# A change to a kernel

A Trainium2 kernel in raw Bass. Each change is traced through the code before it is run; then its result is given, and at the end why.

## The inputs

From the reference program:

~~~python
kernel_name = 'mk_gnn_preln_d1_gnn_r32_d9c630'
~~~

The reference program's inputs, by name, type and shape:

~~~text
x: float32 [500, 256]
src: int32 [16500]
dst: int32 [16500]
edge_attr_128: float32 [16500, 128]
edge_weight: float32 [16500]
L0_gnn_w1: float32 [256, 64]
L0_gnn_b1: float32 [64]
L0_gnn_kw1: float32 [128, 32]
L0_gnn_kb1: float32 [32]
L0_gnn_kw2: float32 [32, 4160]
L0_gnn_kb2: float32 [4160]
L0_gnn_w2: float32 [64, 256]
L0_gnn_b2: float32 [256]
L0_gnn_g_in: float32 [256]
L0_gnn_be_in: float32 [256]
L0_gnn_m_in: float32 [256]
L0_gnn_v_in: float32 [256]
L0_gnn_g_msg: float32 [64]
L0_gnn_be_msg: float32 [64]
L0_gnn_m_msg: float32 [64]
L0_gnn_v_msg: float32 [64]
L0_gnn_g_upd: float32 [64]
L0_gnn_be_upd: float32 [64]
L0_gnn_m_upd: float32 [64]
L0_gnn_v_upd: float32 [64]
L0_gnn_g_out: float32 [256]
L0_gnn_be_out: float32 [256]
L0_gnn_m_out: float32 [256]
L0_gnn_v_out: float32 [256]
~~~

## The kernel

This version passes the check below. Parts that the changes do not touch are left out, as marked.

~~~python
import concourse.bass as bass
from concourse import mybir
from contextlib import ExitStack
N, D, E, H, KH, DE = 500, 256, 16500, 64, 32, 128
P = 128
TILES = -(-E // P)
QT = 4
HT = QT // 2
GQ = 4
GT = QT * GQ
GROUPS = TILES // GT
assert TILES == GROUPS * GT + 1
FQUADS = GROUPS * GQ
QUADS = FQUADS + 1
PAIRS = 2 * FQUADS + 1
HALVES = 4
# ... lines 17 to 29 stand in the diff
    fp32, bf16, fp16, i32, u32 = (mybir.dt.float32, mybir.dt.bfloat16, mybir.dt.float16, mybir.dt.int32,
                                  mybir.dt.uint32)
    ALU = mybir.AluOpType
    ACT = mybir.ActivationFunctionType
    AX = mybir.AxisListType
    ds = bass.ds
    table = nc.dram_tensor("m_table", (2 * N, P), fp32).ap()
    with ExitStack() as ctx:
        def sb(name, shape, dt=fp32):
            return ctx.enter_context(nc.sbuf_tensor(name, shape, dt))
        def pb(name, shape, dt=fp32):
            return ctx.enter_context(nc.psum_tensor(name, shape, dt))
        def sem(name):
            return ctx.enter_context(nc.semaphore(name))
        xs = sb("xs", [NP, 2, 2, D])
        srcb = sb("srcb", [P, FQUADS * HT * P], fp16)
        srce = sb("srce", [P, TILES], i32)
        dste = sb("dste", [P, TILES], i32)
        tile_i = sb("tile_i", [P, TILES], i32)
        we = sb("we", [P, TILES])
        ea = sb("ea", [P, LEAD + 1, GT * P])
        ea_last = sb("ea_last", [P, P])
        w1s = sb("w1s", [P, 2, H])
        kw1s = sb("kw1s", [P, KH])
        kbd = sb("kbd", [P, CA, P])
        w2s = sb("w2s", [P, D])
# ... lines 56 to 62 stand in the diff
        sd = sb("sd", [P, 4])
        rs = sb("rs", [P, 4])
        nt = sb("nt", [P, 4])
        scl = sb("scl", [P, 4])
        bia = sb("bia", [P, 4])
        varo = sb("varo", [P, D])
        sdo = sb("sdo", [P, D])
        rso = sb("rso", [P, D])
        nto = sb("nto", [P, D])
        w2e = sb("w2e", [P, D])
        xb = sb("xb", [NP, 2, 2, D])
        st = sb("st", [NP, NC, 6])
        mv = sb("mv", [NP, NC, 2])
        lv = sb("lv", [NP, NC])
        lsd = sb("lsd", [NP, NC])
        lrs = sb("lrs", [NP, NC])
        lnt = sb("lnt", [NP, NC])
        lnb = sb("lnb", [NP, NC])
        h = sb("h", [NP, NC, D])
        lit = sb("lit", [P, 2, N])
        mt = sb("mt", [H, N])
        m3 = sb("m3", [NP, NC, 3, H], bf16)
        mrem = sb("mrem", [NP, NC, H])
        mrem2 = sb("mrem2", [NP, NC, H])
        mtab = sb("mtab", [NP, NC, 2, P])
        nid = sb("nid", [P, NC])
        par_i = sb("par_i", [P, TILES], i32)
        tpar_i = sb("tpar_i", [P, TILES], i32)
        par = sb("par", [P, TILES, 2])
        src2 = sb("src2", [P, TILES], i32)
        base = sb("base", [P, TILES])
        half_f = sb("half_f", [1, TILES + 3])
        half_i = sb("half_i", [1, TILES + 3], i32)
        rel = sb("rel", [P, TILES])
        off = sb("off", [P, TILES])
        off2 = sb("off2", [P, TILES])
# ... lines 99 to 129 stand in the diff
        h_ready = sem("h_ready")
        hT_ready = sem("hT_ready")
        li_ready = sem("li_ready")
        z_ready = sem("z_ready")
        mt_ready = sem("mt_ready")
        mT_ready = sem("mT_ready")
        m3_ready = sem("m3_ready")
        mtab_ready = sem("mtab_ready")
        table_sent = sem("table_sent")
        consts_ready = sem("consts_ready")
        bad_ready = sem("bad_ready")
        badsum_ready = sem("badsum_ready")
# ... lines 142 to 147 stand in the diff
        onehot_ready = sem("onehot_ready")
        front_done = sem("front_done")
        sm_ready = sem("sm_ready")
        rhs_ready = sem("rhs_ready")
        back_done = sem("back_done")
        prod_ready = sem("prod_ready")
        added = sem("added")
        sweep_done = sem("sweep_done")
        u_done = sem("u_done")
        updt_ready = sem("updt_ready")
        rows_ready = sem("rows_ready")
        w2e_ready = sem("w2e_ready")
        out_mm = sem("out_mm")
# ... lines 161 to 166 stand in the diff
            missed = eng.value_load(flag[0:1, 0:1], min_val=0, max_val=P)
            with eng.If(missed > 0):
                with eng.Fori(1, SWEEPS + 1) as s:
                    eng.wait_ge(sweep_done, s)
                    sweep(s)
                eng.wait_ge(sweep_done, SWEEPS + 1)
            eng.end_ifs()
# ... lines 174 to 200 stand in the diff
                sp.wait_ge(out_ready, 2 * c + 2)
                sp.dma_start(rows_of[:, c], outs[:, c]).then_inc(out_sent, 16)
# ... lines 203 to 232 stand in the diff
                            out=sg[:, slot, t, :], out_offset=None, in_=table,
                            in_offset=bass.IndirectOffsetOnAxis(ap=gfix[:, slot, t:t + 1].bitcast(u32), axis=0)
                        ).then_inc(gathered[slot], 16)
# ... lines 236 to 254 stand in the diff
                    gather(q)
                group(0, first=True)
                with pool.Fori(1, GROUPS - 1) as g:
                    group(g)
                group(GROUPS - 1, last=True)
# ... lines 260 to 272 stand in the diff
            act.wait_ge(scales_ready, 1)
            for c in range(NC):
                nc.scalar.activation(h[:, c, :], xs[:, c // 2, c % 2, :], ACT.Relu, scale=lrs[:, c:c + 1],
                                     bias=lnb[:, c:c + 1]).then_inc(h_ready, 1)
            act.wait_ge(scales_ready, 2)
            act.wait_ge(hT_ready, 1)
            for a in range(2):
                nc.scalar.activation(lit[:, a, :], pf[:, a, 0:N], ACT.Relu, scale=scl[:, a:a + 1],
                                     bias=bia[:, a:a + 1]).then_inc(li_ready, 1)
            act.wait_ge(z_ready, 1)
            nc.scalar.activation(mt[:], pa[0:H, 0, 0:N], ACT.Relu, scale=scl[0:H, 2:3],
                                 bias=bia[0:H, 2:3]).then_inc(mt_ready, 1)
# ... lines 285 to 294 stand in the diff
                        act.wait_ge(back_done, p0 + 2 * (qi - 1))
                    for t in range(HT):
                        for b in range(2):
                            ins = nc.scalar.activation(sm[:, pq, t, b, :], pf[:, pq, t * H:(t + 1) * H], ACT.Copy,
                                                       scale=par[:, ds(tile + t, 1), b])
                    ins.then_inc(sm_ready, 1)
                def take_products(qi, q, h, tiles=HT, first=False):
                    act.wait_ge(back_done, p0 + 2 * qi + (h + 1))
# ... lines 303 to 321 stand in the diff
            sweeps(act, sweep)
            act.wait_ge(u_done, 1)
            nc.scalar.activation(updt[:], pr[:, 0, 0:N // 2], ACT.Relu, scale=scl[:, 3:4],
                                 bias=bia[:, 3:4]).then_inc(updt_ready, 1)
        @block.vector
        def _(dve):
            done = [0]
            def step(ins):
                done[0] += 1
                ins.then_inc(dv, 1)
                dve.wait_ge(dv, done[0])
            def inverse_root(r, s, v, t):
                step(nc.vector.reciprocal(r, s))
                step(nc.vector.tensor_tensor(t, r, r, ALU.mult))
# ... lines 336 to 341 stand in the diff
            step(ins)
            for c in range(NC):
                ins = nc.vector.bn_aggr(mv[:, c, :], st[:, c, :])
            step(ins)
            step(nc.vector.tensor_scalar_add(lv[:], mv[:, :, 1], LN_EPS))
            dve.wait_ge(ld["cols"], 16)
            nc.vector.tensor_scalar_add(var[:], colp[:, 12:16], BN_EPS).then_inc(stats_ready, 1)
            dve.wait_ge(roots_ready, 1)
            dve.wait_ge(stats_ready, 1)
            inverse_root(lrs[:], lsd[:], lv[:], lnt[:])
            step(nc.vector.tensor_tensor(lnb[:], mv[:, :, 0], lrs[:], ALU.mult))
            nc.vector.tensor_scalar_mul(lnb[:], lnb[:], -1.0).then_inc(scales_ready, 1)
            inverse_root(rs[:], sd[:], var[:], nt[:])
            step(nc.vector.tensor_tensor(scl[:], colp[:, 0:4], rs[:], ALU.mult))
            step(nc.vector.tensor_copy(nt[:], colp[:, 8:12]))
            step(nc.vector.tensor_tensor(nt[:, 2:3], colp[:, 10:11], colp[:, 16:17], ALU.subtract))
            step(nc.vector.tensor_tensor(nt[:], nt[:], scl[:], ALU.mult))
            nc.vector.tensor_tensor(bia[:], colp[:, 4:8], nt[:], ALU.subtract).then_inc(scales_ready, 1)
# ... lines 360 to 370 stand in the diff
            step(nc.vector.tensor_copy(par[:, :, 1], par_i[:]))
            nc.vector.tensor_scalar(par[:, :, 0], par[:, :, 1], -1.0, 1.0, ALU.mult, ALU.add)
            nc.vector.tensor_scalar_mul(src2[:], srce[:], 2.0)
            step(nc.vector.tensor_single_scalar(tpar_i[:], tile_i[:], 1, op=ALU.bitwise_and))
            step(nc.vector.tensor_tensor(base[:], tile_i[:], tpar_i[:], ALU.subtract))
            step(nc.vector.tensor_scalar_mul(half_f[:, 0:TILES], base[0:1, :], 0.5))
            step(nc.vector.tensor_copy(half_i[:], half_f[:]))
            step(nc.vector.tensor_tensor(rel[:], dste[:], base[:], ALU.subtract))
            def slot_weights():
                for a in range(HALVES):
                    for b in range(2):
                        ins = nc.vector.scalar_tensor_tensor(out=wsel[:, :, b, a], in0=rel[:],
                                                             scalar=float(2 * a + b), in1=we[:],
                                                             op0=ALU.is_equal, op1=ALU.mult)
                return ins
            def half_weights():
                return nc.vector.tensor_tensor(wa[:], wsel[:, :, 0, :], wsel[:, :, 1, :], ALU.add)
            step(slot_weights())
            half_weights().then_inc(index_ready, 1)
            step(nc.vector.tensor_scalar_add(off[:], rel[:], -MID))
# ... lines 391 to 406 stand in the diff
            nc.vector.tensor_copy(mtab[:, :, 1, H:P], mp).then_inc(mtab_ready, 1)
            step(nc.vector.tensor_copy(m3[:, :, 0, :], mp))
            step(nc.vector.tensor_tensor(mrem[:], mp, m3[:, :, 0, :], ALU.subtract))
            step(nc.vector.tensor_copy(m3[:, :, 1, :], mrem[:]))
# ... lines 411 to 421 stand in the diff
            dve.wait_ge(cleared, 1)
            def sweep(s):
                f0, q0, p0, a0 = s * FQUADS, s * QUADS, s * PAIRS, s * TILES
                first_sweep = isinstance(s, int)
                def one_hot(qi, slot, chunks=range(NC), first=False):
                    if chunks[0] == 0 and not first:
                        dve.wait_ge(front_done, f0 + (qi - 3))
                    for c in chunks:
                        ins = nc.vector.tensor_scalar(oh[:, slot, c, :], srcb[0:NP, ds(qi * (HT * P), HT * P)],
                                                      nid[0:NP, c:c + 1], None, ALU.is_equal)
                    if chunks[-1] == NC - 1:
                        ins.then_inc(onehot_ready, 1)
                def outer(t0, qi, q, h, tiles=HT, first=False):
                    if h == 0:
                        dve.wait_ge(r_ready, q0 + (qi + 1))
                    if not first:
# ... lines 438 to 444 stand in the diff
                    dve.reg_load(regs[0:tiles], half_i[0:1, ds(t0, tiles)])
                    return [dve.snap(r, min_val=0, max_val=AW - HALVES) for r in regs[0:tiles]]
                def add(place, qi, q, t, first=False):
                    if t % HT == 0:
# ... lines 449 to 456 stand in the diff
                    for q in range(GQ):
                        qi, t0 = g * GQ + q, g * GT + q * QT
                        outers = 2 if not last or q < GQ - 2 else 1 if q == GQ - 2 else 0
                        one_hots = not last or q == 0
                        places = load_places(t0)
                        for t in range(QT):
                            add(places[t], qi, q, t, first and q == 0)
                            if t % HT == 0 and t // HT < outers:
                                outer(t0 + 2 * QT, qi + 2, q + 2, t // HT, HT if outers == 2 else 1)
# ... lines 466 to 472 stand in the diff
                    one_hot(q, q, first=True)
                for q in range(2):
                    for h in range(2):
# ... lines 476 to 482 stand in the diff
                    with dve.Fori(GROUPS - LEAD, GROUPS - 1) as g:
                        group(g)
                else:
                    with dve.Fori(1, GROUPS - 1) as g:
                        group(g)
                group(GROUPS - 1, last=True)
                add(load_places(TILES - 1, 1)[0], FQUADS, GQ, 0)
                dve.wait_ge(added, a0 + TILES)
            sweep(0)
            dve.sem_inc(sweep_done, 1)
            dve.wait_ge(flag_ready, 1)
            missed = dve.value_load(flag[0:1, 0:1], min_val=0, max_val=P)
            with dve.If(missed > 0):
                nc.vector.memset(am[:], 0.0)
                nc.vector.memset(base[:], float(-WIN))
                nc.vector.memset(half_f[:], float(-HALVES)).then_inc(win_step, 1)
                with dve.Fori(1, SWEEPS + 1) as s:
                    dve.wait_ge(sweep_done, s)
                    dve.wait_ge(win_step, s * 4 - 3)
                    nc.vector.tensor_scalar_add(half_f[:], half_f[:], float(HALVES))
                    nc.vector.tensor_scalar_add(base[:], base[:], float(WIN)).then_inc(win_step, 1)
# ... lines 504 to 512 left out
                    dve.sem_inc(sweep_done, 1)
            dve.end_ifs()
            dve.wait_ge(roots_ready, 2)
            inverse_root(rso[:], sdo[:], varo[:], nto[:])
            step(nc.vector.tensor_tensor(rso[:], rso[:], rowp[:, 0, :], ALU.mult))
            dve.wait_ge(ld["w2"], 32)
            nc.vector.tensor_tensor(w2e[:], w2s[:], rso[:], ALU.mult).then_inc(w2e_ready, 1)
            step(nc.vector.tensor_tensor(nto[:], rowp[:, 4, :], rowp[:, 2, :], ALU.subtract))
            step(nc.vector.tensor_tensor(nto[:], nto[:], rso[:], ALU.mult))
            step(nc.vector.tensor_tensor(nto[:], nto[:], rowp[:, 1, :], ALU.add))
            for c in range(NC):
                ins = nc.vector.tensor_tensor(xb[:, c // 2, c % 2, :], xs[:, c // 2, c % 2, :], nto[0:NP, :], ALU.add)
            step(ins)
            for c in range(NC):
                dve.wait_ge(out_mm, c + 1)
                nc.vector.tensor_tensor(outs[:, c // 2, c % 2, :], xb[:, c // 2, c % 2, :],
# ... lines 529 to 545 stand in the diff
                for a in range(2):
# ... lines 547 to 560 stand in the diff
                                          ident[0:H, 0:H])
            ins.then_inc(mT_ready, 1)
# ... lines 563 to 572 stand in the diff
                f0, q0, p0 = s * FQUADS, s * QUADS, s * PAIRS
                first_sweep = isinstance(s, int)
                def front(qi, slot, first=False):
                    pe.wait_ge(onehot_ready, f0 + (qi + 1))
                    if not first:
                        pe.wait_ge(sm_ready, f0 + (qi - 1))
                    pq = slot % 2
                    for t in range(HT):
                        for c in range(NC):
                            for part in range(3):
                                ins = nc.tensor.matmul(pf[:, pq, t * H:(t + 1) * H],
                                                       oh[:, slot, c, t * P:(t + 1) * P], m3[:, c, part, :],
                                                       start=c == 0 and part == 0, stop=c == NC - 1 and part == 2)
# ... lines 586 to 611 stand in the diff
                        if not (last and q == GQ - 1):
# ... lines 613 to 619 stand in the diff
                if first_sweep:
                    with pe.Fori(1, GROUPS - LEAD) as g:
                        group(g, edge=True)
                    with pe.Fori(GROUPS - LEAD, GROUPS - 1) as g:
                        group(g)
                else:
                    with pe.Fori(1, GROUPS - 1) as g:
                        group(g)
                group(GROUPS - 1, last=True)
# ... lines 629 to 638 stand in the diff
            pe.wait_ge(w2e_ready, 1)
            for c in range(2):
                for b in range(2):
                    nc.tensor.matmul(pa[0:NP, 2 * c + b, 0:D], updt[b * H:(b + 1) * H, c * NP:(c + 1) * NP],
                                     w2e[b * H:(b + 1) * H, :], start=True, stop=True).then_inc(out_mm, 1)
def kernel(x, src, dst, edge_attr_128, edge_weight, **params):
    import numpy as np
    import concourse.bacc as bacc
    from concourse import mybir as mb
    from concourse.bass_utils import run_bass_kernel_spmd
    p = {k[len("L0_gnn_"):]: np.asarray(v) for k, v in params.items()}
    src, dst, w = np.asarray(src), np.asarray(dst), np.asarray(edge_weight)
    pad = TILES * P - E
    src = np.concatenate([src, np.zeros(pad, src.dtype)])
    dst = np.concatenate([dst, np.repeat(dst[-1:], pad)])
    w = np.concatenate([w, np.zeros(pad, w.dtype)])
    kern = np.concatenate([p["kw2"], p["kb2"][None]]).reshape(C1, H + 1, H)
    wide = lambda v: np.concatenate([v, np.zeros(P - H, v.dtype)])
    twice = lambda v: np.concatenate([v, v])
    cols = [c for k in ("g", "be", "m", "v") for c in
            (p[k + "_in"][:P], p[k + "_in"][P:], wide(p[k + "_msg"]), twice(p[k + "_upd"]))] + [wide(p["b1"])]
    rows = [p[k + "_out"] for k in ("g", "be", "m", "v")] + [p["b2"], p["kb1"]]
    arrays = {
        "x": np.asarray(x),
        "src_row": src[:FQUADS * QT * P].reshape(FQUADS, 2, HT * P)[:, 1].reshape(1, -1),
        "src_col": src.reshape(TILES, P).T,
        "dst": dst.reshape(TILES, P).T,
        "tile_dst": dst[None, ::P],
        "w": w.reshape(TILES, P).T,
        "ea_t": np.concatenate([np.asarray(edge_attr_128), np.zeros((pad, DE), np.float32)]).T,
        "w1": p["w1"], "kw1": p["kw1"],
        "kmat": kern[:, 1:, :].transpose(2, 0, 1), "kmat0": kern[:, 0, :], "w2": p["w2"],
        "cols": np.stack(cols, axis=1), "rows": np.concatenate(rows)[None, :],
        "const": np.concatenate([np.eye(P), np.arange(P)[:, None]], axis=1).astype(np.float32),
# ... lines 673 to 676 left out
    args.append(nc.dram_tensor("out_x", (N, D), mb.dt.float32, kind="ExternalOutput").ap())
# ... lines 678 to 680 left out
~~~

## The check

Each version is built for the chip and then run in the instruction-level simulator with its race detector on. The run must end, and the outputs must be finite and agree with the reference within bounds. A version can fail by a data race, a semaphore race, a deadlock, NaN or inf, wrong values, a read of memory that it has not written, or a refusal by the build. The simulator fills memory that was never written with NaN and refuses most reads of bytes that still belong to an earlier tile. The race detector takes semaphore waits and drains, with what follows from them, as order. Queue order serves between TensorE's matmuls and transposes, except in the row-tile case below; on another engine it does not order a compute instruction's write after an earlier compute instruction's read, whatever the distance. It also counts as data races, when nothing orders them, two engines on one PSUM bank and 32-partition quadrant, reads included; two matmuls from different row tiles of one tiling mode into one bank and quadrant; and two Pool instructions in which different Q7 cores both read or both write the same 16 partitions, the cores being counted from each operand's start partition. A wait on an engine's compute instruction covers its earlier compute instructions. Most reads of SBUF or PSUM bytes last written under another tensor's name are refused, padding included.

## Change 1, to the kernel above

~~~diff
--- before.py
+++ after.py
@@ -17,13 +17,17 @@
 WIN = 2 * HALVES
 C1 = KH + 1
 RW = HALVES * C1
-TW = RW + 2 * HALVES
-CA = C1 + 2
+TW = RW + WIN
+ODD_B, MAIN, EVEN_B = 0, 2, C1 + 2
+CA = EVEN_B + 2
 AW = N // 2 + HALVES - 1
 NC, NP = 4, N // 4
 SWEEPS = -(-N // WIN)
-EARLY = 2
-LEAD = 3
+LEAD = 4
+BEFORE = LEAD + 1
+EDGE_STEPS = BEFORE + FQUADS - LEAD * GQ
+SRC_PARTS = (3 * GQ, 10, 10)
+assert sum(SRC_PARTS) == FQUADS
 BN_EPS = LN_EPS = 1e-5
 MID = (WIN - 1) / 2
 def gnn_kernel(nc, x, src_row, src_col, dst, tile_dst, w, ea_t, w1, kw1, kmat, kmat0, w2, cols, rows, const, out):
@@ -56,7 +60,6 @@
         colp = sb("colp", [P, 17])
         rowp = sb("rowp", [P, 5, D])
         kb1b = sb("kb1b", [P, KH])
-        kb1n = sb("kb1n", [P, KH])
         cst = sb("cst", [P, P + 1])
         ident, pcol = cst[:, 0:P], cst[:, P:P + 1]
         var = sb("var", [P, 4])
@@ -99,31 +102,34 @@
         worst = sb("worst", [P, 1])
         bad = sb("bad", [P, 1])
         ones = sb("ones", [P, 1])
+        root_of_one = sb("root_of_one", [P, 1])
         flag = sb("flag", [1, 1], i32)
         wsel = sb("wsel", [P, TILES, 2, HALVES])
         wa = sb("wa", [P, TILES, HALVES])
-        rsb = sb("rsb", [P, TILES, KH])
-        rq = sb("rq", [P, GQ, QT, C1])
+        rsb = sb("rsb", [P, TILES, C1])
+        rq = sb("rq", [P, GQ, QT, H])
         oh = sb("oh", [NP, GQ, NC, HT * P], bf16)
         sg = sb("sg", [P, GQ, HT, P])
         sm = sb("sm", [P, 2, HT, 2, H])
         gfix = sb("gfix", [P, GQ, HT], i32)
         rhs = sb("rhs", [P, 2, QT, C1, HALVES])
-        prod = sb("prod", [P, GQ, HT, TW])
+        prod = sb("prod", [P, GQ, HT * TW])
         am = sb("am", [P, CA, AW])
-        updt = sb("updt", [P, N // 2])
-        outs = sb("outs", [NP, 2, 2, D])
+        updt = lit[:, 0, 0:N // 2]
+        outs = h[:].rearrange("p (c b) d -> p c b d", b=2)
         pf = pb("pf", [P, 2, 512])
         pr = pb("pr", [P, 2, 512])
         pa = pb("pa", [P, 4, 512])
-        ld = {k: sem("ld_" + k) for k in ("x", "src0", "src1", "srce", "dst", "tile", "w", "w1", "kw1", "k", "w2",
+        ld = {k: sem("ld_" + k) for k in ("x", "src0", "src1", "src2", "srce", "dst", "tile", "w", "w1", "kw1", "k", "w2",
                                           "cols", "rows", "kb1", "cst", "ea_last")}
-        ea_pre = [sem(f"ea_pre{i}") for i in range(LEAD)]
+        ea_first = [sem(f"ea_first{i}") for i in range(GQ)]
+        ea_pre = [sem(f"ea_pre{i}") for i in range(1, LEAD)]
         ea_in = [sem(f"ea_in{i}") for i in range(GQ)]
         gathered = [sem(f"gathered{i}") for i in range(GQ)]
         dv = sem("dv")
         win_step = sem("win_step")
         cleared = sem("cleared")
+        ones_ready = sem("ones_ready")
         stats_ready = sem("stats_ready")
         roots_ready = sem("roots_ready")
         scales_ready = sem("scales_ready")
@@ -142,6 +148,7 @@
         flag_ready = sem("flag_ready")
         index_ready = sem("index_ready")
         index_fixed = sem("index_fixed")
+        gather_may_start = sem("gather_may_start")
         edge_done = sem("edge_done")
         edge_taken = sem("edge_taken")
         r_ready = sem("r_ready")
@@ -161,6 +168,10 @@
         out_ready = sem("out_ready")
         out_sent = sem("out_sent")
         block = ctx.enter_context(nc.Block())
+        def steps_taken(qi, edge):
+            if not edge:
+                return EDGE_STEPS
+            return max(BEFORE + qi - 2, BEFORE) if isinstance(qi, int) else qi + (BEFORE - 2)
         def sweeps(eng, sweep):
             sweep(0)
             eng.wait_ge(flag_ready, 1)
@@ -174,27 +185,32 @@
         @block.sync
         def _(sp):
             sp.dma_start(xs[:], x.rearrange("(c p b) d -> p c b d", p=NP, b=2)).then_inc(ld["x"], 16)
+            sp.dma_start(kw1s[:], kw1).then_inc(ld["kw1"], 16)
             sp.dma_start(colp[:], cols).then_inc(ld["cols"], 16)
-            sp.dma_start(cst[:], const).then_inc(ld["cst"], 16)
-            sp.dma_start(kw1s[:], kw1).then_inc(ld["kw1"], 16)
+            for q in range(GQ):
+                sp.dma_start(ea[:, 0, q * QT * P:(q + 1) * QT * P],
+                             ea_t[:, q * QT * P:(q + 1) * QT * P]).then_inc(ea_first[q], 16)
             sp.dma_start(w1s[:], w1.rearrange("(a p) k -> p a k", p=P)).then_inc(ld["w1"], 16)
-            for g in range(LEAD):
-                sp.dma_start(ea[:, g, :], ea_t[:, g * GT * P:(g + 1) * GT * P]).then_inc(ea_pre[g], 16)
             sp.dma_start(ea_last[:], ea_t[:, (TILES - 1) * P:]).then_inc(ld["ea_last"], 16)
+            for g in range(1, LEAD):
+                sp.dma_start(ea[:, g, :], ea_t[:, g * GT * P:(g + 1) * GT * P]).then_inc(ea_pre[g - 1], 16)
             def load_quad(g, q):
                 col = g * (GT * P) + q * (QT * P)
                 sp.dma_start(ea[:, LEAD, q * QT * P:(q + 1) * QT * P],
                              ea_t[:, ds(col, QT * P)]).then_inc(ea_in[q], 16)
+            sp.wait_ge(table_sent, 16)
             for q in range(GQ):
                 load_quad(LEAD, q)
             sp.wait_ge(cleared, 2)
             for b in range(2):
-                sp.dma_start(kbd[b * H:(b + 1) * H, 0:C1, b * H:(b + 1) * H], kmat).then_inc(ld["k"], 16)
-                sp.dma_start(kbd[0:C1, C1 + b, b * H:(b + 1) * H], kmat0).then_inc(ld["k"], 16)
+                to = slice(b * H, (b + 1) * H)
+                sp.dma_start(kbd[to, MAIN:MAIN + C1, to], kmat).then_inc(ld["k"], 16)
+                sp.dma_start(kbd[0:C1, EVEN_B + b, to], kmat0).then_inc(ld["k"], 16)
+                sp.dma_start(kbd[H:H + C1, ODD_B + b, to], kmat0).then_inc(ld["k"], 16)
                 sp.dma_start(w2s[b * H:(b + 1) * H, :], w2).then_inc(ld["w2"], 16)
             with sp.Fori(LEAD, GROUPS - 1) as g:
                 for q in range(GQ):
-                    sp.wait_ge(edge_done, g * GQ + (q + 2))
+                    sp.wait_ge(edge_done, g * GQ + (q + (BEFORE - LEAD * GQ + 1)))
                     load_quad(g + 1, q)
             rows_of = out.rearrange("(c p b) d -> p c b d", p=NP, b=2)
             for c in range(2):
@@ -203,30 +219,24 @@
             sp.wait_ge(out_sent, 32)
         @block.gpsimd
         def _(pool):
-            half = LEAD * GQ * HT * P
-            pool.dma_start(srcb[:, 0:half], src_row[:, 0:half].to_broadcast([P, half])).then_inc(ld["src0"], 16)
-            pool.dma_start(srcb[:, half:],
-                           src_row[:, half:].to_broadcast([P, FQUADS * HT * P - half])).then_inc(ld["src1"], 16)
+            def load_src(part):
+                cols = slice(sum(SRC_PARTS[:part]) * HT * P, sum(SRC_PARTS[:part + 1]) * HT * P)
+                pool.dma_start(srcb[:, cols], src_row[:, cols].to_broadcast([P, SRC_PARTS[part] * HT * P])
+                               ).then_inc(ld[f"src{part}"], 16)
+            load_src(0)
             nc.gpsimd.memset(am[:], 0.0).then_inc(cleared, 1)
             nc.gpsimd.memset(kbd[:], 0.0).then_inc(cleared, 1)
             pool.wait_ge(consts_ready, 1)
             def sweep(s):
                 q0, p0 = s * QUADS, s * PAIRS
                 first_sweep = isinstance(s, int)
-                def fix_indices(t0, qi, slot, tiles=HT, first=False):
-                    if not first:
-                        pool.wait_ge(back_done, p0 + 2 * (qi - 3) - 1)
+                def fix_indices(t0, slot, tiles=HT):
                     nc.gpsimd.tensor_tensor(gfix[:, slot, 0:tiles], src2[:, ds(t0, tiles)], par_i[:, ds(t0, tiles)],
                                             ALU.add).then_inc(index_fixed, 1)
-                def make_r(t0, qi, slot, fixed, tiles=QT, first=False):
-                    if first_sweep:
-                        pool.wait_ge(edge_taken, QUADS if tiles == 1 else qi + 2)
+                def wait_to_gather(qi, first=False):
+                    pool.wait_ge(index_fixed, q0 + (qi + 1))
                     if not first:
-                        pool.wait_ge(back_done, p0 + 2 * (qi - 3))
-                    pool.wait_ge(index_fixed, q0 + fixed)
-                    nc.gpsimd.tensor_tensor(rq[:, slot, 0:tiles, 0:KH], rsb[:, ds(t0, tiles), :],
-                                            kb1b[:].unsqueeze(1).to_broadcast([P, tiles, KH]),
-                                            ALU.add).then_inc(r_ready, 1)
+                        pool.wait_ge(back_done, p0 + 2 * (qi - 4) + 1)
                 def gather(slot, tiles=HT):
                     for t in range(tiles):
                         pool.indirect_dma_start(
@@ -236,19 +246,21 @@
                 def group(g, first=False, last=False):
                     for q in range(GQ):
                         qi, t0 = g * GQ + q, g * GT + q * QT
-                        slot, tiles = (q + 3) % GQ, HT
-                        if last and q > 0:
-                            tiles = 1 if q == 1 else 0
-                        if tiles:
-                            fix_indices(t0 + 3 * QT, qi + 3, slot, tiles, first and q == 0)
-                        if not (last and q == GQ - 1):
-                            make_r(t0 + 2 * QT, qi + 2, (q + 2) % GQ, qi + 4 if tiles else QUADS,
-                                   1 if last and q == GQ - 2 else QT, first and q < 2)
-                        gather(slot, tiles)
-                for q in range(GQ - 1):
-                    fix_indices(q * QT, q, q, first=True)
-                for q in range(2):
-                    make_r(q * QT, q, q, GQ - 1, first=True)
+                        if last and q > 1:
+                            continue
+                        wait_to_gather(qi + 3, first and q == 0)
+                        if last and q == 1:
+                            pool.sem_inc(gather_may_start, 1)
+                        else:
+                            pool.wait_ge(gathered[q], s * (GROUPS * 16 * HT + 16 * (q == 0)) + (g + 1) * (16 * HT))
+                            fix_indices(t0 + GQ * QT, q, 1 if last else HT)
+                        gather((q + 3) % GQ, 1 if last and q == 1 else HT)
+                        if first and first_sweep and q < 2:
+                            load_src(q + 1)
+                for q in range(GQ):
+                    fix_indices(q * QT, q)
+                wait_to_gather(GQ - 1, first=True)
+                pool.sem_inc(gather_may_start, 1)
                 if first_sweep:
                     pool.wait_ge(table_sent, 16)
                 for q in range(GQ - 1):
@@ -260,13 +272,14 @@
             sweeps(pool, sweep)
         @block.scalar
         def _(act):
+            act.dma_start(cst[:], const).then_inc(ld["cst"], 16)
             act.dma_start(srce[:], src_col).then_inc(ld["srce"], 16)
             act.dma_start(dste[:], dst).then_inc(ld["dst"], 16)
             act.dma_start(tile_i[:], tile_dst.to_broadcast([P, TILES])).then_inc(ld["tile"], 16)
             act.dma_start(we[:], w).then_inc(ld["w"], 16)
             act.dma_start(kb1b[:], rows[:, 5 * D:].to_broadcast([P, KH])).then_inc(ld["kb1"], 16)
-            act.dma_start(rowp[:].rearrange("p a d -> p (a d)"),
-                          rows[:, 0:5 * D].to_broadcast([P, 5 * D])).then_inc(ld["rows"], 16)
+            act.wait_ge(ones_ready, 1)
+            nc.scalar.activation(root_of_one[:], ones[:], ACT.Sqrt)
             act.wait_ge(stats_ready, 1)
             nc.scalar.activation(lsd[:], lv[:], ACT.Sqrt)
             nc.scalar.activation(sd[:], var[:], ACT.Sqrt).then_inc(roots_ready, 1)
@@ -285,10 +298,19 @@
             act.wait_ge(mtab_ready, 1)
             act.dma_start(table.rearrange("(c p b2 b) k -> p c (b2 b k)", c=2, b2=2, b=2),
                           mtab[:].rearrange("p (c b2) b k -> p c (b2 b k)", c=2)).then_inc(table_sent, 16)
+            act.dma_start(rowp[:].rearrange("p a d -> p (a d)"),
+                          rows[:, 0:5 * D].to_broadcast([P, 5 * D])).then_inc(ld["rows"], 16)
             act.wait_ge(rows_ready, 1)
             nc.scalar.activation(sdo[:], varo[:], ACT.Sqrt).then_inc(roots_ready, 1)
             def sweep(s):
                 f0, p0, t0 = s * FQUADS, s * PAIRS, s * TILES
+                first_sweep = isinstance(s, int)
+                def take_r(tile, qi, slot, steps, tiles=QT, first=False):
+                    act.wait_ge(edge_taken, steps)
+                    if not first:
+                        act.wait_ge(back_done, p0 + 2 * (qi - 3))
+                    nc.scalar.activation(rq[:, slot, 0:tiles, 0:C1], rsb[:, ds(tile, tiles), :],
+                                         ACT.Relu).then_inc(r_ready, 1)
                 def place_messages(qi, tile, pq, first=False):
                     act.wait_ge(front_done, f0 + (qi + 1))
                     if not first:
@@ -303,19 +325,29 @@
                     if not first:
                         act.wait_ge(added, t0 + QT * (qi - 1))
                     slot = 2 * (q % 2) + h
-                    nc.scalar.copy(prod[:, slot, 0:tiles, :].rearrange("p t n -> p (t n)"),
-                                   pa[:, slot, 0:tiles * TW]).then_inc(prod_ready, 1)
-                def group(g, first=False, last=False):
+                    nc.scalar.copy(prod[:, slot, 0:tiles * TW], pa[:, slot, 0:tiles * TW]).then_inc(prod_ready, 1)
+                def group(g, first=False, last=False, edge=False):
                     for q in range(GQ):
                         qi, tile = g * GQ + q, g * GT + q * QT
                         if not (last and q == GQ - 1):
                             place_messages(qi + 1, tile + QT + HT, (q + 1) % 2, first and q == 0)
+                        if not (last and q == GQ - 1):
+                            take_r(tile + 2 * QT, qi + 2, (q + 2) % GQ, steps_taken(qi, edge),
+                                   1 if last and q == GQ - 2 else QT, first and q < 2)
                         for h in range(2):
                             take_products(qi, q, h, first=first and q < 2)
+                for q in range(2):
+                    take_r(q * QT, q, q, BEFORE, first=True)
                 place_messages(0, HT, 0, first=True)
-                group(0, first=True)
-                with act.Fori(1, GROUPS - 1) as g:
-                    group(g)
+                group(0, first=True, edge=first_sweep)
+                if first_sweep:
+                    with act.Fori(1, GROUPS - LEAD) as g:
+                        group(g, edge=True)
+                    with act.Fori(GROUPS - LEAD, GROUPS - 1) as g:
+                        group(g)
+                else:
+                    with act.Fori(1, GROUPS - 1) as g:
+                        group(g)
                 group(GROUPS - 1, last=True)
                 take_products(FQUADS, GQ, 0, 1)
             act.wait_ge(index_ready, 1)
@@ -336,6 +368,7 @@
                 step(nc.vector.tensor_tensor(t, t, v, ALU.mult))
                 step(nc.vector.tensor_scalar(t, t, -0.5, 1.5, ALU.mult, ALU.add))
                 step(nc.vector.tensor_tensor(r, r, t, ALU.mult))
+            nc.vector.memset(ones[:], 1.0).then_inc(ones_ready, 1)
             dve.wait_ge(ld["x"], 16)
             for c in range(NC):
                 ins = nc.vector.bn_stats(st[:, c, :], xs[:, c // 2, c % 2, :])
@@ -360,11 +393,10 @@
             dve.wait_ge(ld["cst"], 16)
             for c in range(NC):
                 nc.vector.tensor_scalar(nid[:, c:c + 1], pcol, 2.0, float(2 * NP * (c // 2) + c % 2), ALU.mult, ALU.add)
-            nc.vector.memset(ones[:], 1.0)
             nc.vector.memset(mtab[:], 0.0)
             nc.vector.memset(half_f[:], 0.0)
-            nc.vector.memset(pa[:, 2:4, 0:HT * TW], 0.0)
-            step(nc.vector.memset(rq[:, :, :, KH:C1], 1.0))
+            nc.vector.memset(rsb[:, :, KH:C1], 1.0)
+            step(nc.vector.memset(rq[:], 0.0))
             for k in ("srce", "dst", "tile", "w"):
                 dve.wait_ge(ld[k], 16)
             step(nc.vector.tensor_single_scalar(par_i[:], dste[:], 1, op=ALU.bitwise_and))
@@ -391,16 +423,14 @@
             step(nc.vector.tensor_tensor(off2[:], off[:], off[:], ALU.mult))
             step(nc.vector.reduce_max(worst[:], off2[:], AX.X))
             nc.vector.tensor_scalar(bad[:], worst[:], MID * MID + 0.5, None, ALU.is_gt).then_inc(bad_ready, 1)
+            dve.sem_inc(consts_ready, 1)
+            def take_edge_layer(t0, number, bank, tiles=QT):
+                dve.wait_ge(edge_done, number + 1)
+                nc.vector.tensor_tensor(
+                    rsb[:, ds(t0, tiles), 0:KH], pr[:, bank, 0:tiles * KH].rearrange("p (t c) -> p t c", c=KH),
+                    kb1b[:].unsqueeze(1).to_broadcast([P, tiles, KH]), ALU.add).then_inc(edge_taken, 1)
             dve.wait_ge(ld["kb1"], 16)
-            step(nc.vector.tensor_scalar_mul(kb1n[:], kb1b[:], -1.0))
-            dve.sem_inc(consts_ready, 1)
-            def take_edge_layer(t0, order, pq, tiles=QT):
-                dve.wait_ge(edge_done, order + 1)
-                nc.vector.tensor_tensor(
-                    rsb[:, ds(t0, tiles), :], pr[:, pq, 0:tiles * KH].rearrange("p (t c) -> p t c", c=KH),
-                    kb1n[:].unsqueeze(1).to_broadcast([P, tiles, KH]), ALU.max).then_inc(edge_taken, 1)
-            for i in range(EARLY):
-                take_edge_layer(i * QT, i, i % 2)
+            take_edge_layer(0, 0, 0, GT)
             dve.wait_ge(mT_ready, 1)
             mp = pa[0:NP, 1, 0:NC * H].rearrange("p (c k) -> p c k", k=H)
             nc.vector.tensor_copy(mtab[:, :, 0, 0:H], mp)
@@ -411,11 +441,10 @@
             step(nc.vector.tensor_tensor(mrem2[:], mrem[:], m3[:, :, 1, :], ALU.subtract))
             nc.vector.tensor_copy(m3[:, :, 2, :], mrem2[:]).then_inc(m3_ready, 1)
             dve.wait_ge(badsum_ready, 1)
-            step(nc.vector.tensor_copy(flag[:], pa[0:1, 0, 0:1]))
-            nc.vector.memset(pa[:, 0:2, 0:HT * TW], 0.0).then_inc(flag_ready, 1)
-            for i in range(EARLY, LEAD * GQ):
-                take_edge_layer(i * QT, i, i % 2)
-            take_edge_layer((TILES - 1), LEAD * GQ, (LEAD * GQ) % 2, 1)
+            nc.vector.tensor_copy(flag[:], pa[0:1, 0, 0:1]).then_inc(flag_ready, 1)
+            for g in range(1, LEAD):
+                take_edge_layer(g * GT, g, g % 2, GT)
+            take_edge_layer(TILES - 1, LEAD, LEAD % 2, 1)
             dve.wait_ge(ld["rows"], 16)
             nc.vector.tensor_scalar_add(varo[:], rowp[:, 3, :], BN_EPS).then_inc(rows_ready, 1)
             regs = [dve.alloc_register(f"half{t}") for t in range(QT)]
@@ -438,7 +467,7 @@
                         dve.wait_ge(back_done, p0 + 2 * (qi - 2) + (h + 1))
                     at = slice(h * HT, h * HT + tiles)
                     nc.vector.tensor_tensor(
-                        rhs[:, q % 2, at], rq[:, q % GQ, at].unsqueeze(3).to_broadcast([P, tiles, C1, HALVES]),
+                        rhs[:, q % 2, at], rq[:, q % GQ, at, 0:C1].unsqueeze(3).to_broadcast([P, tiles, C1, HALVES]),
                         wa[:, ds(t0 + h * HT, tiles), :].unsqueeze(2).to_broadcast([P, tiles, C1, HALVES]),
                         ALU.mult).then_inc(rhs_ready, 1)
                 def load_places(t0, tiles=QT):
@@ -449,8 +478,9 @@
                         dve.wait_ge(prod_ready, p0 + 2 * qi + (t // HT + 1))
                     if not (first and t == 0 and first_sweep):
                         dve.wait_ge(added, a0 + QT * qi + t)
-                    win = am[:, :, ds(place, HALVES)]
-                    got = prod[:, 2 * (q % 2) + t // HT, t % HT, :]
+                    blocks = slice(ODD_B, EVEN_B) if t % 2 else slice(MAIN, CA)
+                    win = am[:, blocks, ds(place, HALVES)]
+                    got = prod[:, 2 * (q % 2) + t // HT, t % HT * TW:(t % HT + 1) * TW]
                     nc.vector.tensor_tensor(win, win, got.rearrange("p (c a) -> p c a", a=HALVES),
                                             ALU.add).then_inc(added, 1)
                 def group(g, first=False, last=False, edge=False):
@@ -466,7 +496,7 @@
                             if t % HT == 1 and one_hots:
                                 one_hot(qi + 3, (q + 3) % GQ, range(t - 1, t + 1), first and q == 0)
                         if edge:
-                            take_edge_layer(t0 + LEAD * GT, qi + (LEAD * GQ + 1), (q + 1) % 2)
+                            take_edge_layer(t0 + LEAD * GT, qi + BEFORE, (q + BEFORE) % 2)
                 if first_sweep:
                     dve.wait_ge(ld["src0"], 16)
                 for q in range(GQ - 1):
@@ -476,7 +506,8 @@
                         outer(q * QT, q, q, h, first=True)
                 group(0, first=True, edge=first_sweep)
                 if first_sweep:
-                    dve.wait_ge(ld["src1"], 16)
+                    for part in (1, 2):
+                        dve.wait_ge(ld[f"src{part}"], 16)
                 if first_sweep:
                     with dve.Fori(1, GROUPS - LEAD) as g:
                         group(g, edge=True)
@@ -529,17 +560,19 @@
                                         pa[0:NP, c, 0:D], ALU.add).then_inc(out_ready, 1)
         @block.tensor
         def _(pe):
-            def edge_layer(order, ea_quad, pq, tiles=QT, first=False):
-                if not first:
-                    pe.wait_ge(edge_taken, order - 1)
+            def edge_layer(number, ea_tiles, bank, first_tile=0, tiles=QT):
+                if not isinstance(number, int) or number >= 2:
+                    pe.wait_ge(edge_taken, number - 1)
                 for t in range(tiles):
-                    ins = nc.tensor.matmul(pr[:, pq, t * KH:(t + 1) * KH], ea_quad[:, t * P:(t + 1) * P], kw1s[:],
-                                           start=True, stop=True)
-                ins.then_inc(edge_done, 1)
-            def early_edge_layer(i):
-                if i % GQ == 0:
-                    pe.wait_ge(ea_pre[i // GQ], 16)
-                edge_layer(i, ea[:, i // GQ, (i % GQ) * QT * P:(i % GQ + 1) * QT * P], i % 2, first=i < 2)
+                    ins = nc.tensor.matmul(pr[:, bank, (first_tile + t) * KH:(first_tile + t + 1) * KH],
+                                           ea_tiles[:, t * P:(t + 1) * P], kw1s[:], start=True, stop=True)
+                return ins
+            def first_quad(q):
+                pe.wait_ge(ea_first[q], 16)
+                return edge_layer(0, ea[:, 0, q * QT * P:(q + 1) * QT * P], 0, q * QT)
+            pe.wait_ge(ld["kw1"], 16)
+            first_quad(0)
+            first_quad(1)
             pe.wait_ge(ld["cst"], 16)
             for c in range(NC):
                 pe.wait_ge(h_ready, c + 1)
@@ -547,14 +580,13 @@
                     ins = nc.tensor.transpose(pf[:, a, c * NP:(c + 1) * NP], h[:, c, a * P:(a + 1) * P],
                                               ident[0:NP, 0:NP])
             ins.then_inc(hT_ready, 1)
+            first_quad(2)
             pe.wait_ge(ld["w1"], 16)
             for a in range(2):
                 pe.wait_ge(li_ready, a + 1)
                 ins = nc.tensor.matmul(pa[0:H, 0, 0:N], w1s[:, a, :], lit[:, a, :], start=a == 0, stop=a == 1)
             ins.then_inc(z_ready, 1)
-            pe.wait_ge(ld["kw1"], 16)
-            for i in range(EARLY):
-                early_edge_layer(i)
+            first_quad(3).then_inc(edge_done, 1)
             pe.wait_ge(mt_ready, 1)
             for c in range(NC):
                 ins = nc.tensor.transpose(pa[0:NP, 1, c * H:(c + 1) * H], mt[:, c * NP:(c + 1) * NP],
@@ -563,10 +595,11 @@
             pe.wait_ge(consts_ready, 1)
             pe.wait_ge(bad_ready, 1)
             nc.tensor.matmul(pa[0:1, 0, 0:1], bad[:], ones[:], start=True, stop=True).then_inc(badsum_ready, 1)
-            for i in range(EARLY, LEAD * GQ):
-                early_edge_layer(i)
+            for g in range(1, LEAD):
+                pe.wait_ge(ea_pre[g - 1], 16)
+                edge_layer(g, ea[:, g, :], g % 2, tiles=GT).then_inc(edge_done, 1)
             pe.wait_ge(ld["ea_last"], 16)
-            edge_layer(LEAD * GQ, ea_last, (LEAD * GQ) % 2, 1)
+            edge_layer(LEAD, ea_last, LEAD % 2, tiles=1).then_inc(edge_done, 1)
             pe.wait_ge(m3_ready, 1)
             pe.wait_ge(flag_ready, 1)
             def sweep(s):
@@ -586,26 +619,29 @@
                     ins.then_inc(front_done, 1)
                 def back(g, qi, q, tiles=QT, first=False):
                     pq, slot = q % 2, q % GQ
-                    for t in range(tiles):
-                        h = t // HT
-                        if t == 0:
+                    for h in range(-(-tiles // HT)):
+                        n = min(tiles, HT)
+                        if h == 0:
                             visits = (g + 1) * (16 * HT) if tiles == QT else GROUPS * 16 * HT + 16
                             pe.wait_ge(gathered[slot], s * (GROUPS * 16 * HT + 16 * (slot == 0)) + visits)
-                        if t == HT:
+                            pe.wait_ge(r_ready, q0 + (qi + 1))
+                        else:
                             pe.wait_ge(sm_ready, f0 + (qi + 1))
-                        if t % HT == 0:
-                            pe.wait_ge(rhs_ready, p0 + 2 * qi + (h + 1))
-                        if t % HT == 0 and not first:
+                        pe.wait_ge(rhs_ready, p0 + 2 * qi + (h + 1))
+                        if not first:
                             pe.wait_ge(prod_ready, p0 + 2 * qi + (h - 3))
-                        bank = pa[:, 2 * pq + h, (t % HT) * TW:(t % HT + 1) * TW]
-                        messages = sg[:, slot, t, :] if h == 0 else sm[:, pq, t - HT].rearrange("p b k -> p (b k)")
-                        nc.tensor.matmul(bank[:, 0:RW], messages, rhs[:, pq, t].rearrange("p c a -> p (c a)"),
-                                         start=True, stop=True)
-                        ins = nc.tensor.matmul(bank[0:C1, RW:TW], rq[:, slot, t, :],
-                                               wsel[:, ds(g * GT + (q * QT + t), 1), :, :]
-                                               .rearrange("p t b a -> p (t b a)"), start=True, stop=True)
-                        if t % HT == HT - 1 or t == tiles - 1:
-                            ins.then_inc(back_done, 1)
+                        bank = pa[:, 2 * pq + h, :]
+                        for i in range(n):
+                            messages = sg[:, slot, i, :] if h == 0 else sm[:, pq, i].rearrange("p b k -> p (b k)")
+                            at = i * (RW + 2 * WIN)
+                            nc.tensor.matmul(bank[:, at:at + RW], messages,
+                                             rhs[:, pq, h * HT + i].rearrange("p c a -> p (c a)"),
+                                             start=True, stop=True)
+                        nc.tensor.matmul(bank[:, RW:RW + n * WIN],
+                                         rq[:, slot, h * HT:(h + 1) * HT, :].rearrange("p t c -> p (t c)"),
+                                         wsel[:, ds(g * GT + (q * QT + h * HT), n), :, :]
+                                         .rearrange("p t b a -> p (t b a)"),
+                                         start=True, stop=True).then_inc(back_done, 1)
                 def group(g, first=False, last=False, edge=False):
                     for q in range(GQ):
                         qi = g * GQ + q
@@ -613,7 +649,8 @@
                             front(qi + 1, (q + 1) % GQ, first=first and q == 0)
                         if edge:
                             pe.wait_ge(ea_in[q], (g + 1) * 16)
-                            edge_layer(qi + (LEAD * GQ + 1), ea[:, LEAD, q * QT * P:(q + 1) * QT * P], (q + 1) % 2)
+                            edge_layer(qi + BEFORE, ea[:, LEAD, q * QT * P:(q + 1) * QT * P],
+                                       (q + BEFORE) % 2).then_inc(edge_done, 1)
                         back(g, qi, q, first=first and q < 2)
                 front(0, 0, first=True)
                 group(0, first=True, edge=first_sweep)
@@ -629,10 +666,10 @@
                 back(GROUPS - 1, FQUADS, GQ, 1)
             sweeps(pe, sweep)
             pe.wait_ge(sweep_done, 1)
-            pe.wait_ge(ld["k"], 64)
+            pe.wait_ge(ld["k"], 96)
             for c in range(CA):
-                rows_in = P if c < C1 else C1
-                ins = nc.tensor.matmul(pr[:, 0, 0:N // 2], kbd[0:rows_in, c, :], am[0:rows_in, c, 0:N // 2],
+                rows = slice(0, P if c < EVEN_B else C1)
+                ins = nc.tensor.matmul(pr[:, 0, 0:N // 2], kbd[rows, c, :], am[rows, c, 0:N // 2],
                                        start=c == 0, stop=c == CA - 1)
             ins.then_inc(u_done, 1)
             pe.wait_ge(updt_ready, 1)
~~~

### Trace

1. Hunks in order.
 - Constants: `TW = RW + WIN` = 132+8 = 140, `CA` 35→37 with `ODD_B, MAIN, EVEN_B` = 0, 2, 35; `LEAD` 4, `BEFORE` 5, `EDGE_STEPS` = 5+32-16 = 21, `SRC_PARTS`.
 - Buffers: `kb1n` goes, `root_of_one` comes, `rsb` [.,129,33], `rq` padded to 64, `prod` flat, `updt` aliases `lit`, `outs` aliases `h`.
 - Semaphores: `src2`, `ea_first`, `ea_pre`, `ones_ready`, `gather_may_start`.
 - SP: new load order, three `kmat0`/`kmat` DMAs per b, shifted `edge_done` wait.
 - Pool: `load_src`, `fix_indices`, `wait_to_gather`; `make_r` removed.
 - ACT: moved DMAs, a Sqrt warm-up, `take_r`, split loops.
 - DVE: PSUM memsets removed, `take_edge_layer` adds the bias, `add` picks blocks by parity.
 - PE: edge layers of 16 tiles, one bias matmul per half, last matmuls with 37 blocks.

2. SBUF space: `ea` alone grows 8192 B. Each tensor per partition, rounded up to 32 B:
 - xs 4096, srcb 16384, four [P,129] loads 2176, ea 40960: 63616.
 - ea_last, w1s, kw1s, kbd 18944, w2s: 84736.
 - colp, rowp, kb1b, cst, six 4-wide tensors: 90816; five [P,256]: 95936.
 - xb and layer-norm scraps: 100320; h, lit, mt: 110432; m3, mrem, mrem2, mtab, nid: 118144.
 - Index tensors and [P,1] ones: 124256; wsel, wa: 130464; rsb 17056: 147520; rq, oh, sg, sm: 165952.
 - gfix, rhs, prod: 174688; am 37472: 212160.
 
 The Trainium skill's SBUF page gives about 208 KiB usable. It fits by about 700 B, without 5096 B for separate `updt` and `outs`. The margin is thin, and a larger alignment rule is not known.

3. Are all PSUM columns that `take_products` copies written, now that the memsets are gone? With n=2, tile 0 fills 0:132, the bias matmul `bank[:, RW:RW + n * WIN]` fills 132:148, tile 1 at `i * (RW + 2 * WIN)` = 148 fills 148:280. `tiles * TW` = 280. With n=1: 0:132 and 132:140, copy of 140. All three outputs have M=128. No hole, and each matmul has `start=True, stop=True`, so cleared bits harm nothing.

4. Does `add` pair the columns with the right blocks? Even tile: `prod` 0:140 is 33 main blocks then two bias blocks, onto `slice(MAIN, CA)` = 2..36. Odd tile: 140:280 is two bias blocks then 33 main ones, onto `slice(ODD_B, EVEN_B)` = 0..34. Each is 35·4 = 140.

 The stationary `rq[:, slot, h*HT:(h+1)*HT, :]` is 128 columns: tile 0's r on output rows 0:33, tile 1's on 64:97. So rows 64:97 of an even bias block hold a cross term. `rows = slice(0, P if c < EVEN_B else C1)` reads only 0:33 of even blocks. Odd blocks read all 128, but `kbd` there is zero from the Pool memset outside `kbd[H:H + C1, ODD_B + b, to]`. The cross terms are finite since r is, and DVE zeroes the padding of `rq`. `rows` is local to the PE function, so ACT's DRAM `rows` is untouched. `ld["k"]` receives 6·16 = 96.

5. Edge layer banks. PE number 0 writes bank 0 in four quads, 16·32 = 512 columns, one bank exactly; `first_quad(3)` increments `edge_done`. Number 1 uses bank 1 with no wait. Number 2 reuses bank 0 after `edge_taken` ≥ 1, number 3 after ≥ 2, number 4 (last tile) after ≥ 3. In-loop qi=0 is number 5, bank (0+5)%2 = 1, waits ≥ 4, so number 3 has been read. qi=15 is number 20, bank 0, waits ≥ 19. DVE waits `edge_done` ≥ number+1. No two engines meet in one bank.

 SP: g=4, q=0 waits 16+(5-16+1) = 6, the completion of number 5 that read `ea[:, 4, ...]` quad 0. g=6, q=3 waits 17, number 16, which is qi=11. Correct.

6. Can `take_r` read `rsb` too early, or hang? Quads 0..15 come from numbers 0..3; `BEFORE`=5 covers them and the last tile. Quad k≥16 needs `edge_taken` ≥ k-10. At qi=14 the wait is 17, need 6. After the edge loop the wait is 21, the total. DVE reaches qi+6 after its iteration qi, so ACT iteration qi waits for DVE iteration qi-3, and qi=16 for DVE iteration 15. That one needs `take_r(17)` and `take_products(15)`, both in ACT iteration 15, and PE edge number 20, which of DVE waits only for iteration 13. No cycle.

 The ones column: `memset(rsb[:, :, KH:C1], 1.0)` precedes the `edge_taken` instructions on DVE and is covered by them; Relu keeps 1. Relu(pr+kb1) equals the old max then add.

7. `rq` reuse: `take_r(qi+2)` overwrites the slot of qi-2 and waits `back_done` ≥ 2(qi-1), meaning both halves of qi-2. DVE's `outer` read of that slot precedes through `rhs_ready`, which `back` waits on. PE's own direct read is now covered by `pe.wait_ge(r_ready, q0 + (qi + 1))`. In the last quad, `rq` slot 0's second tile is stale but written, and `wsel` supplies only one tile.

8. Pool gathers. Four `fix_indices` give `index_fixed`=4; gathers 0..2 go out. Group 0, q=0: waits `gathered[0]` ≥ 32 before overwriting `gfix` slot 0 with quad 4, then gathers quad 3. q=1: needs `index_fixed` ≥ 5 and `back_done` ≥ 1, so quad 0's `sg` half has been read before slot 0 is regathered. q=3: `gathered[3]` ≥ 32 is quad 3, issued at q=0. Last group: q=0 fixes the single tile, q=1 waits `index_fixed` ≥ 33 = 4+28+1 and gathers one tile; q>1 is skipped.

 Could a later DMA meet a `gathered` wait? The next gather into a slot is issued after PE's `back_done`, which follows the full count, so no. `gather_may_start` is never waited on, so no wait on it can race. Sweep s restarts after `sweep_done`, which follows every gather.

9. `srcb`: part 0 holds quads 0..11; DVE group 0 reaches one_hot(6). Parts 1 and 2 are issued in Pool group 0 after q=0 and q=1, whose waits, beyond Pool's own index fixes and gathers, need only `back_done` ≥ 1; DVE waits for them after group 0. No cycle.

10. Start-up order. `consts_ready` follows stepped `src2` and `par_i`. PE reads `ones` after `bad_ready`, later on the same DVE queue. SP's `table_sent` wait holds group 4, the `kbd`/`w2` loads and what follows them on SP, which nothing before the table needs. `rowp` moves after the table DMA; DVE waits `ld["rows"]` after its preliminary edge layers, and ACT reaches that DMA from `mtab_ready`, signalled earlier. `flag` is no longer stepped, but each reader waits `flag_ready`.

11. Aliases. ACT writes `updt` (in `lit`) after `u_done`, long after PE read `lit`, and a later PE instruction covers it. DVE writes `outs` (in `h`) after `out_mm`, likewise. The names stay `lit` and `h`, so no foreign-name read. Broadcast `rq[..., 0:C1]` has three free dims, as `wa` in the same instruction already has.

12. Weighing: no fault closes as certain. The riskiest new access is the full-width copy of `pa` without memsets, closed by the bias matmul over 132:148. The leftover risk is the SBUF slack of about 700 B. The forecast is a pass.

Verdict before the run: it passes the check (chance of passing: 83 in 100).

### Result

The version passed the check.

## Why change 1 passed

A near version failed with a data race:

~~~text
PsumBankConflict: PSUM bank conflict (core 0): PE WRITE(pr) and the earlier PE WRITE(pr) both use PSUM bank 2, partitions 0-31, and nothing orders them: the earlier instruction is PE instruction #1108 and engine PE is only synchronized with PE instructions through #1106. PSUM collision: two Tensor Engine matmuls from different row tiles (stationary operands at SBUF partitions 64 and 0, tiling mode 64x128) write the same PSUM bank quadrant (partitions 0-127 and 0-127) without ordering. The PE array runs different row tiles of one tiling mode concurrently; on trn2 this is NRT error 1004 (PSUM_COLLISION) at 4 or more fp32 columns per matmul and silently wrong sums at 1-2 columns.
[cut]
~~~

From that version to this one:

~~~diff
--- before.py
+++ after.py
@@ -669,5 +669,5 @@
             pe.wait_ge(ld["k"], 96)
             for c in range(CA):
-                rows = slice(H, H + C1) if c < MAIN else slice(0, P if c < EVEN_B else C1)
+                rows = slice(0, P if c < EVEN_B else C1)
                 ins = nc.tensor.matmul(pr[:, 0, 0:N // 2], kbd[rows, c, :], am[rows, c, 0:N // 2],
                                        start=c == 0, stop=c == CA - 1)
~~~

The place where it could most easily have broken is the last accumulation into `pr[:, 0, 0:N // 2]`, 37 matmuls in one PSUM bank. Odd bias blocks hold their wanted rows at partitions 64:97. The near version read just those with `slice(H, H + C1) if c < MAIN`, so c = 0 and 1 started at partition 64, while c = 35 and 36 read 0:33 from partition 0.

The message names row tiles 64 and 0 in mode 64x128 on bank 2, partitions 0-127. It does not print the block numbers; likely one of c = 0, 1 against one of c = 35, 36, since c = 2 to 34 use all 128 rows.

The rule, in the message and in the Trainium skill's PSUM page: two TensorE writes from different row tiles of one tiling mode may not meet in one bank and quadrant, and queue order does not serve. At 250 columns the page gives error 1004.

`rows = slice(0, P if c < EVEN_B else C1)` starts every operand at partition 0. The extra rows add nothing: `kbd` is zero there from the Pool memset before `kbd[H:H + C1, ODD_B + b, to]` is loaded, and the `am` rows there are finite: the cross terms come from finite r, and `memset(rq[:], 0.0)` fills the padding.

The trace in hindsight. Step 4 came nearest: it showed that reading all 128 rows of an odd block gives right values, through the zeros in `kbd`. It never asked at which partition each stationary operand starts, so the row-tile rule that this line obeys went unweighed, and step 12 ranked the copy of `pa` as riskiest instead.

Step 8's claim that `gather_may_start` is never waited on holds for the printed lines; some DVE lines are left out. The pass settles step 2's doubt about the thin SBUF slack, the deadlock questions of steps 6 and 9, and the semaphore-race question of step 8, for this run; it says nothing of the chip.

To carry over. When a matmul's operands are sliced to a partition range inside one PSUM accumulation, list each operand's start partition and row count: two row tiles of one tiling mode must not write the same bank and quadrant without ordering beyond the queue's, and zero-padded rows from partition 0 avoid it.
